# A change to a kernel

A Trainium2 kernel in raw Bass. Each change is traced through the code before it is run; then its result is given, and at the end why.

## The inputs

From the reference program:

~~~python
kernel_name = 'mk_xattn_ffn_d2_seqx_r8_d4d31c'
~~~

The reference program's inputs, by name, type and shape:

~~~text
x: float32 [16, 128, 128]
ctx_1024: float32 [16, 128, 128]
L0_xattn_Wq: float32 [128, 8]
L0_xattn_bq: float32 [8]
L0_xattn_Wout: float32 [128, 128]
L0_xattn_bout: float32 [128]
L0_ffn_fc1_A: float32 [32, 128, 64]
L0_ffn_fc1_B: float32 [32, 64, 512]
L0_ffn_fc2_A: float32 [32, 512, 64]
L0_ffn_fc2_B: float32 [32, 64, 128]
L0_ffn_fc1_logits: float32 [32]
L0_ffn_fc2_logits: float32 [32]
L1_xattn_Wq: float32 [128, 128]
L1_xattn_bq: float32 [128]
L1_xattn_Wk: float32 [128, 128]
L1_xattn_bk: float32 [128]
L1_xattn_Wv: float32 [128, 128]
L1_xattn_bv: float32 [128]
L1_xattn_Wo: float32 [128, 128]
L1_xattn_bo: float32 [128]
L1_ffn_w_r1: float32 [128, 32]
L1_ffn_b_r1: float32 [32]
L1_ffn_w_r2: float32 [32, 8]
L1_ffn_b_r2: float32 [8]
L1_ffn_w_h1: float32 [128, 32]
L1_ffn_b_h1: float32 [32]
L1_ffn_w_h2: float32 [32, 1]
L1_ffn_b_h2: float32 [1]
L1_ffn_expert_w1: float32 [8, 256, 64]
L1_ffn_expert_b1: float32 [8, 64]
L1_ffn_expert_w2: float32 [8, 64, 384]
L1_ffn_expert_b2: float32 [8, 384]
L1_ffn_w_s1: float32 [256, 64]
L1_ffn_b_s1: float32 [64]
L1_ffn_w_s2: float32 [64, 384]
L1_ffn_b_s2: float32 [384]
L1_ffn_shared_weight: float32 []
L1_ffn_w_f1: float32 [128, 256]
L1_ffn_b_f1: float32 [256]
L1_ffn_w_f2: float32 [256, 128]
L1_ffn_b_f2: float32 [128]
L1_ffn_integration_weight: float32 [128]
L1_ffn_mu: float32 [128]
~~~

## The kernel

This version passes the check below. Parts that the changes do not touch are left out, as marked.

~~~python
import numpy as np
import concourse.bass as bass
from concourse import mybir
from contextlib import ExitStack
B, S, D = 16, 128, 128
T = B * S
CH = 512
NCH = T // CH
BPC = CH // S
DH, HEADS = 8, 16
NF = S // 2 + 1
TOPK = int(2 * np.log(256))
PRIM, RANK, FF = 32, 64, 512
KC = PRIM * RANK // 128
FT = FF // 128
E, H, HT = 8, 64, 4
ITER = 2
EPS = 1e-5
NEG = -3.0e38
ORDER = (0, 7, 1, 2, 3, 4, 5, 6)
TILES = ((0, None), (1, 0), (1, 1), (2, 0), (2, 1), (3, 0), (3, 1))
NT = len(TILES)
PACK_A = [("wv", 128, D), ("wq8", 128, DH), ("bq8", 128, DH), ("log1", 128, PRIM), ("log2", 128, PRIM),
          ("wout", 128, D), ("cl", 128, NF), ("sl", 128, NF), ("cf", NF, S), ("sf", NF, S),
          ("a1", NF, 1), ("a2", NF, 1), ("bout", 128, 1), ("ident", 128, 128),
          ("bk", 128, 1), ("wk", 128, D), ("wo", 128, D), ("bv", 128, 1), ("bo", 128, 1)]
VK = D + DH
VB = CH // VK
VG = -(-B // VB)
PACK_B = [("ew1", 128, 2 * E * H), ("ws1", 128, 4 * H), ("wq", 128, D), ("bq", 128, 1),
          ("wr1", 128, 32), ("br1", 32, 1), ("wr2", 33, E), ("wh1", 128, 32), ("bh1", 32, 1),
          ("wh2", 32, 1), ("bh2", 128, 1), ("eb1", 128, HT), ("bs1", 128, 1), ("wf1", 128, 2 * D), ("bf1", 128, 2),
          ("wf2", 128, 2 * D), ("bf2", 128, 1), ("iw", 128, 1), ("mu", 128, 1), ("sw", 128, 1),
          ("tile_expert", 128, HT), ("bias_expert", 128, 1), ("iota", 128, E),
          ("sel_e", 128, 3), ("bs2", 128, 3)]
PACK_C = [("ew2", 128, HT * 3 * D), ("ws2", 128, 3 * D), ("eb2", 128, 3 * D)]
def columns(layout):
    at, out = 0, {}
    for name, rows, cols in layout:
        out[name] = (rows, at, cols)
        at += cols
    return out, at
def build(nc, d_xtok, d_xT, d_ctxT, d_packA, d_packB, d_packC, d_a1, d_b1, d_a2, d_b2, d_out):
    F, BF, U32 = mybir.dt.float32, mybir.dt.bfloat16, mybir.dt.uint32
    FR = mybir.dt.float32r
    ALU, ACT, AX = mybir.AluOpType, mybir.ActivationFunctionType, mybir.AxisListType
# ... lines 47 to 49 left out
    SCALE = 1.0 / float(np.sqrt(np.float32(D)))
    ctx = ExitStack()
    with ctx:
        def sb(name, shape, dt=F):
            return ctx.enter_context(nc.sbuf_tensor(name, shape, dt))
        sems = {}
        def sem(name):
            if name not in sems:
                sems[name] = ctx.enter_context(nc.semaphore(name))
            return sems[name]
# ... lines 60 to 73 left out
        PIECE = KC * 128
        ring_at = nc.sbuf_base
        ring = sb("ring", [128, 5 * PIECE])
        def b1_piece(i):
            return ring[:, i * PIECE:(i + 1) * PIECE].rearrange("p (k n) -> p k n", n=FF)
        def a2_piece(f):
            at = (f + 4) % 5
            return ring[:, at * PIECE:(at + 1) * PIECE].rearrange("p (k n) -> p k n", k=KC)
        KP = PIECE // FF
        def A(name, a=0, b=None):
            r, at, n = colA[name]
            return pA[0:r, at + a:at + (n if b is None else b)]
        def W(name, a=0, b=None):
            r, at, n = colB[name]
            return pB[0:r, at + a:at + (n if b is None else b)]
        ps = ctx.enter_context(nc.psum_tensor("ps", [128, 8 * CH], F))
        bank = [ps[:, i * CH:(i + 1) * CH] for i in range(8)]
# ... lines 91 to 143 left out
        eq = sb("eq", [128, BPC, E])
        tif = sb("tif", [128, B, 2])
        rt = sb("rt", [128, 7, B])
        pq_2 = sb("pq", [128, 2, 2 * BPC])
        sq_2 = sb("sq", [128, 2, 2 * BPC])
        swc = sb("swc", [128, 4])
        cf2 = sb("cf2", [128, 2, B])
        IDX0 = 14 * CH
        idx = ring[:, IDX0:IDX0 + T].bitcast(BF).rearrange("p (c a n) -> p c a n", c=NCH, a=2)
        m72 = xtok_f[:, 0:T // 2].bitcast(BF)
        cb = hB_f[:, :].rearrange("p (c a n) -> p c a n", c=NCH, a=2)
        bp_e = sb("bp_e", [128, 3 * D], BF)
        bs2h = sb("bs2h", [128, 3])
        piece = xtok_f[:, 0:9 * D].bitcast(BF).rearrange("p (q n) -> p q n", q=3)
        brem = ctxT[:, 2 * CH:2 * CH + 6 * D]
        iwh = sb("iwh", [128, 1])
        bfi = sb("bfi", [128, 1])
        bh2h = sb("bh2h", [128, 1])
        vT = a1_f
        hid_f = sb("hid", [128, HT * CH])
        hid = hid_f[:, :].rearrange("p (f n) -> p f n", f=HT)
        hs = wz[:, 2 * CH:3 * CH]
        hsh = sb("hsh", [128, 2, CH], FR)
        hm = (wz[:, 0:2 * CH].rearrange("p (k n) -> p k n", k=2),
              ring[:, IDX0 + T:IDX0 + T + 2 * CH].rearrange("p (k n) -> p k n", k=2))
# ... lines 169 to 171 left out
        def C(name):
            r, at, n = colC[name]
            return packC[0:r, at:at + n]
        hm_odd = nc.alloc_sbuf_tensor_at("hm_odd", [128, 2, NT, CH], FR, offset=ring_at)
        ew2_hi = sb("ew2_hi", [128, HT * 3 * D], FR)
        ew2_lo = sb("ew2_lo", [128, HT * 3 * D], FR)
# ... lines 178 to 180 left out
        def placed(name, cols, at):
            return nc.alloc_sbuf_tensor_at(name, [128, cols], FR, offset=at)[:, :]
        w1x_hi = placed("w1x_hi", W1C, b2_at)
        w1x_lo = placed("w1x_lo", W1C, pB_at + 4 * colB["ew1"][1])
        x_hi, x_lo = (placed(n, CH, xtok_at + 4 * (2 + i) * CH) for i, n in enumerate(("x_hi", "x_lo")))
# ... lines 186 to 194 left out
        res = xT
        def ck(c):
            return slice(c * CH, (c + 1) * CH)
        ident = A("ident")
        block = ctx.enter_context(nc.Block())
        def hid_bank(s, j):
            return bank[(1, 0, 5, 0, 5)[j] if s == 0 else (6, 7)[j % 2]]
        def vk_bank(g):
            return bank[2 + g % 2][:, 0:VB * VK].rearrange("p (b n) -> p b n", b=VB)
        STEPS = ITER * NCH
        ALPHA, BETA, GATE = 0, 1, 2
        def parts(s):
            return (BETA, GATE) if s < NCH else (BETA, ALPHA, GATE)
        def group(s, i):
            return 2 * s + i if s < NCH else 2 * NCH + 3 * (s - NCH) + i
        def group_of(s, part):
            return group(s, parts(s).index(part))
        def owner(n):
            s = next(r for r in range(STEPS) if n < group(r, len(parts(r))))
            return s, parts(s)[n - group(s, 0)]
        LAST = group(STEPS - 1, 2)
        def group_ps(n):
            return ps[:, (n % 2) * 3 * CH:(n % 2 + 1) * 3 * CH].rearrange("p (k n) -> p k n", k=3)
        def masked(s):
            return hm_odd if s % 2 else hm_even
        SLOTS = NCH + 2
        LN = {("ffn", 0): 0, ("ffn", 1): 1}
# ... lines 222 to 226 left out
        def _(sp):
# ... lines 228 to 242 left out
            for c in range(NCH):
                sp.wait_ge(sem("res"), c + 1)
                sp.dma_start(d_out[:, ck(c)], res[:, ck(c)]).then_inc(sem("out"), 16)
            sp.wait_ge(sem("out"), 16 * NCH)
        @block.gpsimd
# ... lines 248 to 263 left out
        def _(act):
# ... lines 265 to 283 left out
            act.wait_ge(sem("negmax"), 1)
            act.activation(ecor[:, 0, :], cor[:, 0, :], ACT.Exp, bias=red[:, 6:7]).then_inc(sem("ecor"), 1)
            act.wait_ge(sem("w1_ps"), 1)
            act.activation(w1[:, :], bank[6][:, :], ACT.Copy).then_inc(sem("w1"), 1)
            act.wait_ge(sem("y_ps"), 1)
            act.activation(yb[:, :], bank[4][:, 0:128], ACT.Identity, bias=A("bout")).then_inc(sem("yb"), 1)
            def ln_evac(which, c, dst):
                act.wait_ge(sem("zt_ps"), LN[which, c] + 1)
                act.activation(dst, bank[6][:, :], ACT.Copy).then_inc(sem("z"), 1)
            def z_ffn(c):
                if c >= 2:
                    act.wait_ge(sem("fh_ps"), FT * (c - 1))
                ln_evac("ffn", c, zT[:, c % 2, :])
            def z_att(c):
                if c >= 1:
                    act.wait_ge(sem("q_ps"), c)
                ln_evac("att", c, z3[:, :])
            def gelus(c, tiles):
                for f in tiles:
                    act.wait_ge(sem("fh_ps"), FT * c + f + 1)
                    if c >= 2:
                        act.wait_ge(sem("fo_ps"), c - 1)
                    act.activation(hB[:, c % 2, f, :], bank[2 + f % 2][:, :], ACT.Gelu_apprx_tanh)\
                        .then_inc(sem("fh"), 1)
            def q_evac(c):
                act.wait_ge(sem("q_ps"), c + 1)
                if c == 0:
                    act.wait_ge(sem("bqs"), 1)
                if c >= 2:
                    act.wait_ge(sem("s_ps"), c - 1)
                act.activation(qT[:, c % 2, :], bank[5][:, :], ACT.Identity, bias=bqs[:, 0:1], scale=SCALE)\
                    .then_inc(sem("q"), 1)
            def exps(c):
                act.wait_ge(sem("nmax"), c + 1)
                if c >= 2:
                    act.wait_ge(sem("pn"), c - 1)
                for j in range(BPC):
                    act.activation(prob[:, c % 2, j, :], bank[7][:, j * S:(j + 1) * S], ACT.Exp,
                                   bias=nmax[:, c % 2, j:j + 1], accum_out=psum_[:, c % 2, j:j + 1])\
                        .then_inc(sem("prob"), 1)
            def r1_gelu(c):
                act.wait_ge(sem("r1_ps"), c + 1)
                if c >= 2:
                    act.wait_ge(sem("lg_ps"), c - 1)
                act.activation(r1[0:32, c % 2, :], bank[4][0:32, :], ACT.Gelu, bias=W("br1"))\
                    .then_inc(sem("r1"), 1)
            def second_exp(c, n=1):
                act.wait_ge(sem("dl"), c + n)
                t = slice(c * BPC, (c + n) * BPC)
                act.activation(rt[:, 6, t], rt[:, 4, t], ACT.Exp).then_inc(sem("de"), 1)
            def expand_evac(c, ba, bb):
                for k in range(2):
                    act.wait_ge(sem("idx_ps"), 2 * c + k + 1)
                    act.activation(idx[:, c, k, :], bank[(ba, bb)[k]][:, :], ACT.Copy)\
                        .then_inc(sem("idx"), 1)
            def weights_evac(c, ba, bb):
                for k in range(2):
                    act.wait_ge(sem("c_ps"), 2 * c + k + 1)
                    act.activation(cb[:, c, k, :], bank[(ba, bb)[k]][:, :], ACT.Copy).then_inc(sem("cb"), 1)
            def hidden_gelus(s, tiles=range(HT + 1)):
                for j in tiles:
                    act.wait_ge(sem("hid_ps"), 5 * s + j + 1)
                    if j == HT:
                        if s >= 1:
                            act.wait_ge(sem("hsl"), s)
                        act.activation(hs, hid_bank(s, HT), ACT.Gelu, bias=W("bs1")).then_inc(sem("hs"), 1)
                        if s >= 2:
                            act.wait_ge(sem("part_ps"), group(s - 1, 0))
                        act.activation(hsh[:, s % 2, :], hid_bank(s, HT), ACT.Gelu, bias=W("bs1"))\
                            .then_inc(sem("hsu"), 1)
                    else:
                        if s >= 1:
                            act.wait_ge(sem("hm") if j else sem("hlo"), HT * (s - 1) + j + 1)
                        act.activation(hid[:, j, :], hid_bank(s, j), ACT.Gelu,
                                       bias=W("eb1", j, j + 1)).then_inc(sem("hid"), 1)
            z_ffn(0)
            gelus(0, (0, 1))
            act.wait_ge(sem("in_C"), 16)
            act.activation(ew2_hi[:, :], C("ew2"), ACT.Copy).then_inc(sem("ew2_hi"), 1)
            act.activation(ws2_hi[:, :], C("ws2"), ACT.Copy).then_inc(sem("ew2_hi"), 1)
            act.wait_ge(sem("w2_ps"), 1)
            act.activation(w2[:, :, :], bank[7][:, :].rearrange("p (a d) -> p a d", a=FT), ACT.Copy)\
                .then_inc(sem("w2"), 1)
            gelus(0, (2, 3))
            z_ffn(1)
            for t in range(SLOTS):
                f, a, q, x = (0 <= t - i < NCH for i in range(4))
                if f and t:
# ... lines 372 to 391 left out
                if t == 1:
                    act.wait_ge(sem("in_B"), 16)
                    act.activation(swc[:, 0:1], W("sw"), ACT.Exp, scale=-1.0).then_inc(sem("swe"), 1)
                    act.activation(w1x_hi, pB[:, colB["ew1"][1]:colB["ew1"][1] + W1C], ACT.Copy)\
                        .then_inc(sem("w1x_hi"), 1)
                if x and t < SLOTS - 1:
                    second_exp(t - 3)
# ... lines 399 to 408 left out
            def state_high(s):
                c = s % NCH
                act.wait_ge(sem("hid_ps"), 5 * s)
                if s >= NCH:
                    act.wait_ge(sem("xi"), c + 1)
                act.activation(x_hi, xi[:, ck(c)], ACT.Copy).then_inc(sem("xhi"), 1)
                if s >= NCH:
                    act.wait_ge(sem("v1"), c + 1)
                    act.activation(v_hi, vT[:, ck(c)], ACT.Copy).then_inc(sem("vhi"), 1)
            def refine1(s):
                for j in range(2):
                    act.wait_ge(sem("f1_ps"), 2 * s + j + 1)
                    if s >= 1:
                        act.wait_ge(sem("f2_ps"), s)
                    act.activation(fh[:, j, :], bank[7 - j], ACT.Gelu, bias=W("bf1", j, j + 1))\
                        .then_inc(sem("fhg"), 1)
            def halt1(s):
                act.wait_ge(sem("h1_ps"), s + 1)
                if s >= 1:
                    act.wait_ge(sem("h2_ps"), s)
                act.activation(h1, bank[7][0:32, :], ACT.Gelu, bias=W("bh1")).then_inc(sem("h1"), 1)
            def refine2(s):
                act.wait_ge(sem("f2_ps"), s + 1)
                if s >= 1:
                    act.wait_ge(sem("xi"), s)
                act.activation(rr, bank[7], ACT.Identity, bias=bfi[:, 0:1], scale=iwh[:, 0:1])\
                    .then_inc(sem("rr"), 1)
                act.wait_ge(sem("h2_ps"), s + 1)
                act.activation(th, bank[6], ACT.Tanh, bias=bh2h[:, 0:1], scale=0.5)\
                    .then_inc(sem("th"), 1)
            def squashed(s, part):
# ... lines 440 to 442 left out
                if part == BETA:
# ... lines 444 to 447 left out
                    act.activation(ne, xi[:, ck(s % NCH)], ACT.Identity, bias=W("mu"), scale=-1.0)\
                        .then_inc(sem("ne"), 1)
                act.wait_ge(sem("part_ps"), n + 1)
                out = (al, bg[:, 0], bg[:, 1])[part]
                f, scale, bias = (ACT.Softplus, 1.0, W("bs2", BETA, BETA + 1)) if part == BETA else \
                    (ACT.Tanh, 0.5, bs2h[:, part:part + 1])
                act.activation(out[:, 0], group_ps(n)[:, 0], f, scale=scale, bias=bias).then_inc(sem("squash"), 1)
                act.activation(out[:, 1:3], group_ps(n)[:, 1:3], f, scale=scale).then_inc(sem("squash"), 1)
            def last_gate():
                n = group_of(STEPS - 1, GATE)
                for k in range(3):
                    act.wait_ge(sem("stream_ps"), k + 1)
                    act.activation(bg[:, 1, k], group_ps(n)[:, k, :], ACT.Tanh, scale=0.5,
                                   bias=0.0 if k else bs2h[:, GATE:GATE + 1]).then_inc(sem("stream"), 1)
            act.wait_ge(sem("consts"), 4)
            for s in range(STEPS):
# ... lines 464 to 490 left out
        def _(dve):
            chain = [0]
            def link(ins):
                chain[0] += 1
                ins.then_inc(sem("dve_chain"), 1)
                dve.wait_ge(sem("dve_chain"), chain[0])
# ... lines 497 to 560 left out
            link(dve.max(m8[:, 0, :], cor[:, 0, :]))
            dve.tensor_scalar(red[:, 6:7], m8[:, 0, 0:1], -1.0, None, ALU.mult).then_inc(sem("negmax"), 1)
            link(dve.match_replace(cor[:, 1, :], m8[:, 0, :], cor[:, 0, :], NEG))
            link(dve.max(m8[:, 1, :], cor[:, 1, :]))
# ... lines 565 to 580 left out
            vc, vs = fr[:, 0, 1, :], fr[:, 1, 1, :]
            dve.tensor_scalar(ab_f[:, 0, :], vs, ws, None, ALU.mult).then_inc(sem("spc"), 1)
            dve.tensor_scalar(ab_f[:, 1, :], vc, ws, None, ALU.mult).then_inc(sem("spc"), 1)
            dve.wait_ge(sem("spc"), 2)
            dve.scalar_tensor_tensor(ab_f[:, 2, :], vc, wc, ab_f[:, 0, :], ALU.mult, ALU.add)\
# ... lines 586 to 598 left out
            def ln_stats(which, c):
                n = LN[which, c]
                t = bank[n % 2]
                dve.wait_ge(sem("tok_ps"), n + 1)
                for j in range(BPC):
                    dve.bn_stats(lst[:, n % 2, j, :], t[:, j * D:(j + 1) * D]).then_inc(sem("lst"), 1)
                for j in range(BPC):
                    dve.wait_ge(sem("lst"), BPC * n + j + 1)
                    dve.bn_aggr(lmv[:, n % 2, j, :], lst[:, n % 2, j, :]).then_inc(sem("lmv"), 1)
                dve.wait_ge(sem("lmv"), BPC * (n + 1))
                dve.tensor_scalar(lve[:, n % 2, :], lmv[:, n % 2, :, 1], EPS, None, ALU.add)\
                    .then_inc(sem("lve"), 1)
            def ln_scale(which, c):
                n = LN[which, c]
                t = bank[n % 2]
                dve.wait_ge(sem("lrs"), n + 1)
                if n >= 2:
                    dve.wait_ge(sem("zt_ps"), n - 1)
                for j in range(BPC):
                    dve.tensor_scalar(ztok[:, n % 2, j, :], t[:, j * D:(j + 1) * D], lmv[:, n % 2, j, 0:1],
                                      lrs[:, n % 2, j:j + 1], ALU.subtract, ALU.mult)\
                        .then_inc(sem("ztok"), 1)
            def ffn_add(c):
                dve.wait_ge(sem("fo_ps"), c + 1)
                dve.tensor_tensor(xT[:, ck(c)], bank[4][:, :], xT[:, ck(c)], ALU.add)\
                    .then_inc(sem("x2"), 1)
            def att_max(c):
                dve.wait_ge(sem("s_ps"), c + 1)
                dve.tensor_reduce(nmax[:, c % 2, :], bank[7][:, :].rearrange("p (b k) -> p b k", b=BPC),
                                  AX.X, ALU.max, negate=True).then_inc(sem("nmax"), 1)
            def att_norm(c):
                dve.wait_ge(sem("prob"), BPC * (c + 1))
                link(dve.reciprocal(prec[:, c % 2, :], psum_[:, c % 2, :]))
                if c >= 2:
                    dve.wait_ge(sem("pt_ps"), c - 1)
                dve.tensor_tensor(pn[:, c % 2], prob[:, c % 2],
                                  prec[:, c % 2, :].unsqueeze(2).to_broadcast([128, BPC, S]), ALU.mult)\
                    .then_inc(sem("pn"), 1)
            def att_pt(c):
                dve.wait_ge(sem("pt_ps"), c + 1)
                if c >= 2:
                    dve.wait_ge(sem("o_ps"), c - 1)
                dve.tensor_copy(pT[:, c % 2], bank[5][:, :].rearrange("p (b k) -> p b k", b=BPC))\
                    .then_inc(sem("pT"), 1)
            def att_add(c):
                dve.wait_ge(sem("o_ps"), c + 1)
                dve.scalar_tensor_tensor(xT[:, ck(c)], bank[7][:, :], bvo[:, 0:1], xT[:, ck(c)],
                                         ALU.add, ALU.add).then_inc(sem("x3"), 1)
            def route(c):
                t = slice(c * BPC, (c + 1) * BPC)
                iota = W("iota").unsqueeze(1).to_broadcast([128, BPC, E])
                def spread(i):
                    return rt[:, i, t].unsqueeze(2).to_broadcast([128, BPC, E])
                dve.wait_ge(sem("lg_ps"), c + 1)
                dve.tensor_copy(lg[:, t, :], bank[4][:, 0:BPC * E].rearrange("p (b e) -> p b e", b=BPC))\
                    .then_inc(sem("lg"), 1)
                dve.wait_ge(sem("lg"), c + 1)
                link(dve.tensor_reduce(rt[:, 0, t], lg[:, t, :], AX.X, ALU.max))
                link(dve.tensor_tensor(eq[:, :, :], lg[:, t, :], spread(0), ALU.is_equal))
                link(dve.tensor_tensor(eq[:, :, :], eq[:, :, :], iota, ALU.mult))
                link(dve.tensor_reduce(rt[:, 1, t], eq[:, :, :], AX.X, ALU.min))
                link(dve.tensor_tensor(eq[:, :, :], iota, spread(1), ALU.is_equal))
                link(dve.scalar_tensor_tensor(lg[:, t, :], eq[:, :, :], NEG, lg[:, t, :], ALU.mult, ALU.add))
                link(dve.tensor_reduce(rt[:, 2, t], lg[:, t, :], AX.X, ALU.max))
                dve.tensor_tensor(rt[:, 4, t], rt[:, 2, t], rt[:, 0, t], ALU.subtract).then_inc(sem("dl"), 1)
                link(dve.tensor_tensor(eq[:, :, :], lg[:, t, :], spread(2), ALU.is_equal))
                link(dve.tensor_tensor(eq[:, :, :], eq[:, :, :], iota, ALU.mult))
                link(dve.tensor_reduce(rt[:, 3, t], eq[:, :, :], AX.X, ALU.min))
                dve.tensor_tensor(tif[:, t, 0], rt[:, 1, t], rt[:, 3, t], ALU.min).then_inc(sem("tif"), 1)
                dve.tensor_tensor(tif[:, t, 1], rt[:, 1, t], rt[:, 3, t], ALU.max).then_inc(sem("tif"), 1)
                link(dve.tensor_tensor(rt[:, 5, t], rt[:, 1, t], rt[:, 3, t], ALU.is_lt))
            def weigh(c, n=1):
                t = slice(c * BPC, (c + n) * BPC)
                pq, sq = pq_2[:, :, 0:n * BPC], sq_2[:, :, 0:n * BPC]
                dve.wait_ge(sem("de"), c + 1)
                link(dve.tensor_scalar(pq[:, 1, :], rt[:, 6, t], 1.0, None, ALU.add))
                link(dve.reciprocal(pq[:, 0, :], pq[:, 1, :]))
                link(dve.tensor_tensor(pq[:, 1, :], rt[:, 6, t], pq[:, 0, :], ALU.mult))
                link(dve.tensor_scalar(pq[:, :, :], pq[:, :, :], swc[:, 3:4], None, ALU.mult))
                link(dve.tensor_tensor(sq[:, :, :], pq[:, :, :],
                                       rt[:, 5, t].unsqueeze(1).to_broadcast([128, 2, n * BPC]), ALU.mult))
                link(dve.tensor_tensor(pq[:, :, :], pq[:, :, :], sq[:, :, :], ALU.subtract))
                for k in range(2):
                    dve.tensor_tensor(cf2[:, k, t], sq[:, k, :], pq[:, 1 - k, :], ALU.add)\
                        .then_inc(sem("cf2"), 1)
            def slot_masks(c):
                dve.wait_ge(sem("idx"), 2 * c + 2)
                for k in range(2):
                    p = slice(64 * k, 64 * k + 64)
                    dve.tensor_scalar(m72[p, ck(c)], idx[p, c, k, :], W("bias_expert")[p], None, ALU.is_equal)\
                        .then_inc(sem("m72"), 1)
            def kept(s, j):
                c = s % NCH
                dve.wait_ge(sem("hid"), HT * s + j + 1)
                if j == 0:
                    dve.wait_ge(sem("idx"), 2 * (c + 1))
                    for k in range(2):
                        p = slice(64 * k, 64 * k + 64)
                        dve.scalar_tensor_tensor(hid[p, 0, :], idx[p, c, k, :], W("tile_expert", 0, 1)[p],
                                                 hid[p, 0, :], ALU.is_equal, ALU.mult)\
                            .then_inc(sem("hm" if k else "hm_half"), 1)
                else:
                    if s >= 1 or j == 3:
                        dve.wait_ge(sem("hlo"), HT * s + (0, -1, 2)[j - 1])
                    dve.scalar_tensor_tensor(hm[j % 2], idx[:, c, :, :], W("tile_expert", j, j + 1),
                                             hid[:, j, :].unsqueeze(1).to_broadcast([128, 2, CH]),
                                             ALU.is_equal, ALU.mult).then_inc(sem("hm"), 1)
            def lower(s, j):
                out = masked(s)
                dve.wait_ge(sem("hm"), HT * s + j + 1)
                if j == 0:
                    dve.wait_ge(sem("hm_half"), s + 1)
                    if s >= 2:
                        dve.wait_ge(sem("part_ps"), group(s - 1, 0))
                dve.tensor_copy(out[:, 0, 2 * j - 1:2 * j + 1, :] if j else out[:, 0, 0, :],
                                hm[j % 2] if j else hid[:, 0, :]).then_inc(sem("hhi"), 1)
                dve.wait_ge(sem("hhi"), HT * s + j + 1)
                if j:
                    i = slice(2 * j - 1, 2 * j + 1)
                    dve.tensor_tensor(out[:, 1, i, :], hm[j % 2], out[:, 0, i, :].bitcast(F), ALU.subtract)\
                        .then_inc(sem("hlo"), 1)
                else:
                    dve.tensor_tensor(out[:, 1, 0, :], hid[:, 0, :], out[:, 0, 0, :].bitcast(F), ALU.subtract)\
                        .then_inc(sem("hlo"), 1)
            def state_split(s):
                c = s % NCH
                if s >= 1:
                    dve.wait_ge(sem("hid_ps"), 5 * s)
                if s < 2:
                    dve.tensor_copy(x_hi, xi[:, ck(c)]).then_inc(sem("xhi"), 1)
                dve.wait_ge(sem("xhi"), s + 1)
                dve.tensor_tensor(x_lo, xi[:, ck(c)], x_hi.bitcast(F), ALU.subtract).then_inc(sem("xlo"), 1)
                if s >= NCH:
                    dve.wait_ge(sem("vhi"), c + 1)
                    dve.tensor_tensor(v_lo, vT[:, ck(c)], v_hi.bitcast(F), ALU.subtract).then_inc(sem("vlo"), 1)
            def hidden_masked(s, next_state):
                kept(s, 0)
                kept(s, 1)
                if s == 1:
                    weigh(NCH - 2, 2)
                kept(s, 2)
                if next_state:
                    state_split(s + 1)
                lower(s, 0)
                lower(s, 1)
                kept(s, 3)
                lower(s, 2)
                shared_halves(s)
                lower(s, 3)
            def shared_halves(s):
                dve.wait_ge(sem("hs"), s + 1)
                dve.wait_ge(sem("hsu"), s + 1)
                dve.tensor_tensor(hsh[64:128, s % 2, :], hs[64:128, :], hsh[64:128, s % 2, :].bitcast(F),
                                  ALU.subtract).then_inc(sem("hsl"), 1)
            ln_stats("ffn", 0)
            ln_scale("ffn", 0)
            def consts():
                dve.wait_ge(sem("in_B"), 16)
                dve.tensor_scalar(bqs[:, :], W("bq"), SCALE, None, ALU.mult).then_inc(sem("bqs"), 1)
                dve.tensor_scalar(iwh[:, :], W("iw"), 0.5, None, ALU.mult).then_inc(sem("consts"), 1)
                dve.tensor_scalar(bfi[:, :], W("bf2"), W("iw"), 0.5, ALU.mult, ALU.mult).then_inc(sem("consts"), 1)
                dve.tensor_scalar(bh2h[:, :], W("bh2"), 0.5, None, ALU.mult).then_inc(sem("consts"), 1)
                dve.tensor_scalar(bs2h[:, :], W("bs2"), 0.5, None, ALU.mult).then_inc(sem("consts"), 1)
            def shared_share():
                dve.wait_ge(sem("swe"), 1)
                link(dve.tensor_scalar(swc[:, 1:2], swc[:, 0:1], 1.0, None, ALU.add))
                link(dve.reciprocal(swc[:, 2:3], swc[:, 1:2]))
                link(dve.tensor_scalar(swc[:, 3:4], swc[:, 2:3], -1.0, 1.0, ALU.mult, ALU.add))
            def bias_parts():
                dve.wait_ge(sem("in_C"), 16)
                bias, sel = C("eb2"), "sel_e"
                link(dve.tensor_copy(piece[:, 0, 0:3 * D], bias))
                link(dve.tensor_tensor(brem[:, 0:3 * D], bias, piece[:, 0, 0:3 * D], ALU.subtract))
                link(dve.tensor_copy(piece[:, 1, 0:3 * D], brem[:, 0:3 * D]))
                link(dve.tensor_tensor(brem[:, 3 * D:6 * D], brem[:, 0:3 * D], piece[:, 1, 0:3 * D],
# ... lines 774 to 778 left out
                dve.scalar_tensor_tensor(bp_e[:, :], piece[:, 2, 0:3 * D], W(sel, 2, 3), bp_e[:, :],
                                         ALU.mult, ALU.add).then_inc(sem("bp"), 1)
            def weights_low():
                dve.wait_ge(sem("ew2_hi"), 2)
                dve.tensor_tensor(ew2_lo[:, :], C("ew2"), ew2_hi[:, :].bitcast(F), ALU.subtract)\
                    .then_inc(sem("ew2_lo"), 1)
                dve.tensor_tensor(ws2_lo[:, :], C("ws2"), ws2_hi[:, :].bitcast(F), ALU.subtract)\
                    .then_inc(sem("ew2_lo"), 1)
            consts()
            ln_stats("ffn", 1)
# ... lines 789 to 791 left out
            for t in range(SLOTS):
# ... lines 793 to 818 left out
                if t == 2:
                    shared_share()
                    dve.wait_ge(sem("w1x_hi"), 1)
                    dve.tensor_tensor(w1x_lo, pB[:, colB["ew1"][1]:colB["ew1"][1] + W1C],
                                      w1x_hi.bitcast(F), ALU.subtract).then_inc(sem("w1x_lo"), 1)
                if a:
                    att_pt(t - 1)
                if t == 3:
                    dve.wait_ge(sem("z"), LN["rt", 0] + 1)
                    state_split(0)
                if f:
                    ln_stats("att", t)
                if q and t < SLOTS - 1:
                    route(t - 2)
                if t == SLOTS - 2:
                    kept(0, 0)
                if f:
                    ln_scale("att", t)
            kept(0, 2)
            lower(0, 1)
            kept(0, 3)
            state_split(1)
            lower(0, 2)
            shared_halves(0)
            lower(0, 3)
            route(NCH - 1)
            dve.wait_ge(sem("consts"), 4)
            def stepped(s):
                c, it2 = s % NCH, s >= NCH
                x, v = xi[:, ck(c)], vT[:, ck(c)]
                def thrice(a):
                    return a.unsqueeze(1).to_broadcast([128, 3, CH])
# ... lines 851 to 892 left out
            def refine(s):
                c = s % NCH
                dve.wait_ge(sem("rr"), s + 1)
                dve.wait_ge(sem("th"), s + 1)
                link(dve.scalar_tensor_tensor(rr, th, 1.0, rr, ALU.add, ALU.mult))
                dve.tensor_tensor(xi[:, ck(c)], xi[:, ck(c)], rr, ALU.add).then_inc(sem("xi"), 1)
                if s >= NCH:
                    dve.wait_ge(sem("xi"), s + 1)
                    dve.tensor_tensor(res[:, ck(c)], xi[:, ck(c)], xT[:, ck(c)], ALU.add)\
                        .then_inc(sem("res"), 1)
# ... lines 903 to 916 left out
        def _(pe):
            def mm(out, lhsT, rhs, start=True, stop=True):
                return pe.matmul(out, lhsT, rhs, start=start, stop=stop)
# ... lines 920 to 939 left out
            for c in range(NCH):
                if c >= 2:
                    pe.wait_ge(sem("k"), c - 1)
                if c == 1:
                    pe.wait_ge(sem("bvo"), 1)
                mm(bank[6 + c % 2][:, :], A("wk"), ctxT[:, ck(c)]).then_inc(sem("k_ps"), 1)
            pe.wait_ge(sem("in_x"), 16)
            for b in range(B):
                last = mm(bank[0][:, b * DH:(b + 1) * DH], xT[:, b * S:(b + 1) * S], A("wq8"))
            last.then_inc(sem("q8_ps"), 1)
            def compose_w1(i):
                pe.wait_ge(sem(f"in_b1_{i}"), 16)
                for k in range(i * KP, (i + 1) * KP):
                    last = mm(bank[6][:, :], a1[:, k, :], b1_piece(i)[:, k % KP, :],
                              start=k == 0, stop=k == KC - 1)
                last.then_inc(sem("w1_ps" if i == KC // KP - 1 else "w1_piece"), 1)
            pe.wait_ge(sem("a1s"), 1)
            pe.wait_ge(sem("k"), NCH)
# ... lines 958 to 964 left out
            mm(bank[5][0:NF, 0:128], reB[:, 0, :], A("cf"), stop=False)
            mm(bank[5][0:NF, 0:128], reB[:, 1, :], A("sf"), start=False).then_inc(sem("cor_ps"), 1)
            compose_w1(2)
            compose_w1(3)
            pe.wait_ge(sem("abf"), 2)
            pe.wait_ge(sem("cw"), 1)
            mm(bank[4][:, 0:128], cw[:, 0, :], ab_f[:, 2, :], stop=False)
            mm(bank[4][:, 0:128], cw[:, 1, :], ab_f[:, 3, :], start=False).then_inc(sem("y_ps"), 1)
            def compose_w2(f):
                pe.wait_ge(sem(f"in_a2_{f}"), 16)
                for k in range(KC):
                    last = mm(bank[7][:, f * D:(f + 1) * D], a2_piece(f)[:, k, :], b2[:, k, :],
                              start=k == 0, stop=k == KC - 1)
                if f == FT - 1:
                    last.then_inc(sem("w2_ps"), 1)
            def ln_tok(which, c, ready):
                n = LN[which, c]
                pe.wait_ge(sem(ready), c + 1)
                if n >= 2:
                    pe.wait_ge(sem("ztok"), BPC * (n - 1))
                for j in range(BPC):
                    t = c * BPC + j
                    last = pe.transpose(bank[n % 2][:, j * 128:(j + 1) * 128], xT[:, t * 128:(t + 1) * 128],
                                        ident)
                last.then_inc(sem("tok_ps"), 1)
            def ln_zt(which, c):
                n = LN[which, c]
                pe.wait_ge(sem("ztok"), BPC * (n + 1))
                if n == 0:
                    pe.wait_ge(sem("w1"), 1)
                else:
                    pe.wait_ge(sem("z"), n)
                for j in range(BPC):
                    last = pe.transpose(bank[6][:, j * 128:(j + 1) * 128], ztok[:, n % 2, j, :], ident)
                last.then_inc(sem("zt_ps"), 1)
            def ffn_up(c, tiles):
                pe.wait_ge(sem("z"), LN["ffn", c] + 1)
                for f in tiles:
                    n = FT * c + f
                    if n >= 2:
                        pe.wait_ge(sem("fh"), n - 1)
                    mm(bank[2 + f % 2][:, :], w1[:, f * 128:(f + 1) * 128], zT[:, c % 2, :])\
                        .then_inc(sem("fh_ps"), 1)
            def ffn_down(c, tiles):
                if c >= 1:
                    pe.wait_ge(sem("x2"), c)
                if c >= 3:
                    pe.wait_ge(sem("lg"), c - 2)
                for f in tiles:
                    pe.wait_ge(sem("fh"), FT * c + f + 1)
                    last = mm(bank[4][:, :], w2[:, f, :], hB[:, c % 2, f, :],
                              start=f == 0, stop=f == FT - 1)
                if f == FT - 1:
                    last.then_inc(sem("fo_ps"), 1)
            def q_proj(c):
                pe.wait_ge(sem("z"), LN["att", c] + 1)
                if c >= 1:
                    pe.wait_ge(sem("pT"), c)
                mm(bank[5][:, :], W("wq"), z3[:, :]).then_inc(sem("q_ps"), 1)
            def scores(c):
                pe.wait_ge(sem("q"), c + 1)
                if c >= 1:
                    pe.wait_ge(sem("x3"), c)
                for j in range(BPC):
                    b = c * BPC + j
                    last = mm(bank[7][:, j * S:(j + 1) * S], qT[:, c % 2, j * S:(j + 1) * S],
                              kT[:, b * S:(b + 1) * S])
                last.then_inc(sem("s_ps"), 1)
            def probs_t(c):
                pe.wait_ge(sem("pn"), c + 1)
                for j in range(BPC):
                    last = pe.transpose(bank[5][:, j * S:(j + 1) * S], pn[:, c % 2, j, :], ident)
                last.then_inc(sem("pt_ps"), 1)
            def att_v(c):
                pe.wait_ge(sem("pT"), c + 1)
                for j in range(BPC):
                    b = c * BPC + j
                    last = mm(bank[7][:, j * S:(j + 1) * S], vtok[:, b, :], pT[:, c % 2, j, :])
                last.then_inc(sem("o_ps"), 1)
            def router1(c):
                pe.wait_ge(sem("z"), LN["rt", c] + 1)
                pe.wait_ge(sem("x2"), min(c + 3, NCH))
                if c >= 1:
                    pe.wait_ge(sem("lg"), c)
                mm(bank[4][0:32, :], W("wr1"), xi[:, ck(c)]).then_inc(sem("r1_ps"), 1)
            def router2(c):
                pe.wait_ge(sem("r1"), c + 1)
                for j in range(BPC):
                    last = mm(bank[4][:, j * E:(j + 1) * E], r1[:, c % 2, j * 128:(j + 1) * 128], W("wr2"))
                last.then_inc(sem("lg_ps"), 1)
            def expand(c, ba, bb):
                pe.wait_ge(sem("tif"), 2 * c + 2)
                for k in range(2):
                    for j in range(BPC):
                        t = c * BPC + j
                        last = pe.transpose(bank[(ba, bb)[k]][:, j * 128:(j + 1) * 128],
                                            tif[:, t, k:k + 1].to_broadcast([128, 128]), ident)
                    last.then_inc(sem("idx_ps"), 1)
            def expand_weights(c, ba, bb):
                pe.wait_ge(sem("cf2"), 2 * (min(c, NCH - 2) + 1))
                for k in range(2):
                    pe.wait_ge(sem("idx"), 2 * c + k + 1)
                    for j in range(BPC):
                        t = c * BPC + j
                        last = pe.transpose(bank[(ba, bb)[k]][:, j * 128:(j + 1) * 128],
                                            cf2[:, k, t:t + 1].to_broadcast([128, 128]), ident)
                    last.then_inc(sem("c_ps"), 1)
            def hidden(s, tiles=range(HT + 1)):
# ... lines 1073 to 1077 left out
                for j in tiles:
# ... lines 1079 to 1081 left out
                    elif j >= 2:
                        pe.wait_ge(sem("hid"), HT * s + j - 1)
                    elif s == 0:
                        pe.wait_ge(sem("ztok"), BPC * (LN[("rt", NCH - 2) if j else ("att", NCH - 1)] + 1))
                    elif s == 2:
                        pe.wait_ge(sem("cb"), 2 * (NCH - 1))
                    elif s >= 3:
                        if j == 0:
                            pe.wait_ge(sem("fhg"), 2 * (s - 2))
                        else:
                            pe.wait_ge(sem("h1"), s - 2)
                    out, w = hid_bank(s, j), slice(o, o + 128)
                    mm(out, w1x_hi[:, w], x_hi, stop=False)
                    mm(out, w1x_lo[:, w], x_hi, start=False, stop=False)
                    last = mm(out, w1x_hi[:, w], x_lo, start=False, stop=not it2)
                    if it2:
                        w = slice(o + wd, o + wd + 128)
                        mm(out, w1x_hi[:, w], v_hi, start=False, stop=False)
                        mm(out, w1x_lo[:, w], v_hi, start=False, stop=False)
                        last = mm(out, w1x_hi[:, w], v_lo, start=False)
                    last.then_inc(sem("hid_ps"), 1)
            pe.wait_ge(sem("cw"), 1)
            pe.wait_ge(sem("v"), VG)
            pe.wait_ge(sem("b2s"), 1)
            compose_w2(0)
# ... lines 1107 to 1116 left out
            for t in range(SLOTS):
# ... lines 1118 to 1141 left out
                if t == SLOTS - 1:
                    pe.wait_ge(sem("hid"), 1)
                if q:
                    ln_tok("rt", t - 2, "x3")
# ... lines 1146 to 1180 left out
            pe.wait_ge(sem("x2"), NCH)
            pe.wait_ge(sem("bp"), 1)
            pe.wait_ge(sem("ew2_lo"), 2)
            def controls(s, part, between=None):
                c = s % NCH
                n = group_of(s, part)
# ... lines 1187 to 1191 left out
                def weights(w, j):
                    return w[:, j * 3 * D + part * D:j * 3 * D + (part + 1) * D]
                if n >= 2:
                    pe.wait_ge(sem("squash"), 2 * (n - 1))
                pe.wait_ge(sem("m72"), 2 * (c + 1))
                pe.wait_ge(sem("hsl"), s + 1)
                pe.wait_ge(sem("hlo"), HT * s + 1)
                w_hi, w_lo = weights(ew2_hi, 0), weights(ew2_lo, 0)
                mm(lo, bp_e[top, o], m72[top, ck(c)], stop=False)
# ... lines 1201 to 1211 left out
                for i in (1, 3, 5, 2, 4, 6) if n == LAST else range(1, NT):
                    j, k = TILES[i]
                    if i == 4 and between:
                        between()
                    pe.wait_ge(sem("hlo"), HT * s + j + 1)
                    out = hi if k else lo
                    mm(out, weights(ew2_hi, j), m[:, 0, i, :], start=False, stop=False)
# ... lines 1219 to 1222 left out
                if n != LAST:
                    last.then_inc(sem("part_ps"), 1)
            def refine_a(s):
                pe.wait_ge(sem("xn"), s + 1)
                for j in range(2):
                    if s >= 1:
                        pe.wait_ge(sem("th" if j else "rr"), s)
                    else:
                        pe.wait_ge(sem("cb"), 2 * NCH - 1 + j)
                    mm(bank[7 - j], W("wf1", j * 128, (j + 1) * 128), xn).then_inc(sem("f1_ps"), 1)
            def halt_a(s):
                pe.wait_ge(sem("fhg"), 2 * s + 1)
                mm(bank[7][0:32, :], W("wh1"), xn).then_inc(sem("h1_ps"), 1)
            def refine_b(s):
                pe.wait_ge(sem("fhg"), 2 * s + 2)
                pe.wait_ge(sem("h1"), s + 1)
                if s + 3 < STEPS:
                    pe.wait_ge(sem("hid"), HT * (s + 4))
                for j in range(2):
                    last = mm(bank[7], W("wf2", j * 128, (j + 1) * 128), fh[:, j, :],
                              start=j == 0, stop=j == 1)
                last.then_inc(sem("f2_ps"), 1)
                if s + 3 < STEPS:
                    pe.wait_ge(sem("hsu"), s + 4)
                mm(bank[6], W("wh2").to_broadcast([32, 128]), h1).then_inc(sem("h2_ps"), 1)
            for s in range(STEPS):
                if s + 1 < STEPS:
# ... lines 1250 to 1252 left out
                def weights_3():
                    pe.wait_ge(sem("hid"), 3 * HT)
                    pe.wait_ge(sem("hsu"), 3)
                    expand_weights(NCH - 1, 7, 6)
                def weights_2():
                    pe.wait_ge(sem("idx"), 2 * NCH)
                    expand_weights(NCH - 2, 7, 6)
                def halt():
                    halt_a(s - 1)
                controls(s, BETA, weights_3 if s == 1 else None)
                if s == 0:
                    pe.wait_ge(sem("hid"), 2 * HT)
                    pe.wait_ge(sem("hsu"), 2)
                    expand(NCH - 1, 7, 6)
# ... lines 1267 to 1276 left out
def kernel(**inputs):
    import concourse.bacc as bacc
    from concourse.bass_utils import run_bass_kernel_spmd
    f32 = np.float32
    g = {k: np.asarray(v) for k, v in inputs.items()}
    def col(a, rows=128):
        return np.ascontiguousarray(a.reshape(-1, rows).T)
    def rep(a):
        return np.ascontiguousarray(np.broadcast_to(a.reshape(1, -1), (128, a.size)))
    f = np.arange(NF)[:, None]
    n = np.arange(S)[None, :]
    ang = 2 * np.pi * ((f * n) % S) / S
    twice = np.where((f == 0) | (f == S // 2), 1.0, 2.0)
    shape_only = {"cl": np.cos(ang).T, "sl": np.sin(ang).T, "cf": np.cos(ang), "sf": np.sin(ang),
                  "a1": twice / (S * B * DH), "a2": twice / S, "ident": np.eye(128),
              "iota": np.broadcast_to(np.arange(E)[None, :] - E, (128, E)),
              "tile_expert": np.repeat(np.array(ORDER).reshape(HT, 2).T - E, H, axis=0),
              "bias_expert": np.where(np.arange(128) % 64 < 3 * E, np.arange(128) % E - E, 1)[:, None],
              "sel_e": np.arange(128)[:, None] % 64 // E == np.arange(3)[None, :]}
    shape_only = {k: v.astype(f32) for k, v in shape_only.items()}
    def thrice(a, starts):
        out = np.zeros((128, a.shape[1]), f32)
        for start in starts:
            for q in range(3):
                out[start + q * a.shape[0]:start + (q + 1) * a.shape[0]] = a
        return out
    def halves(a):
        return np.concatenate([a, a], axis=-1)
# ... lines 1305 to 1315 left out
        eb1=col(x("expert_b1")[order]),
# ... lines 1317 to 1323 left out
    def pack(layout):
        at, total = columns(layout)
        out = np.zeros((128, total), f32)
        for name, (rows, a, cols) in at.items():
            out[0:rows, a:a + cols] = parts[name]
        return out
    def rows(a):
        return np.ascontiguousarray(a.reshape(KC, 128, -1).transpose(1, 0, 2))
# ... lines 1332 to 1343 left out
    args = [nc.dram_tensor(k, a.shape, mybir.dt.from_np(a.dtype), kind="ExternalInput").ap()
            for k, a in arrays.items()]
    out = nc.dram_tensor("outT", (D, T), mybir.dt.float32, kind="ExternalOutput").ap()
# ... lines 1347 to 1351 left out
~~~

## The check

Each version is built for the chip and then run in the instruction-level simulator with its race detector on. The run must end, and the outputs must be finite and agree with the reference within bounds. A version can fail by a data race, a semaphore race, a deadlock, NaN or inf, wrong values, a read of memory that it has not written, or a refusal by the build. The simulator fills memory that was never written with NaN and refuses most reads of bytes that still belong to an earlier tile. The race detector takes semaphore waits and drains, with what follows from them, as order. Queue order serves between TensorE's matmuls and transposes, except in the row-tile case below; on another engine it does not order a compute instruction's write after an earlier compute instruction's read, whatever the distance. It also counts as data races, when nothing orders them, two engines on one PSUM bank and 32-partition quadrant, reads included; two matmuls from different row tiles of one tiling mode into one bank and quadrant; and two Pool instructions in which different Q7 cores both read or both write the same 16 partitions, the cores being counted from each operand's start partition. A wait on an engine's compute instruction covers its earlier compute instructions. Most reads of SBUF or PSUM bytes last written under another tensor's name are refused, padding included.

## Change 1, to the kernel above

~~~diff
--- before.py
+++ after.py
@@ -31,7 +31,7 @@
           ("wr1", 128, 32), ("br1", 32, 1), ("wr2", 33, E), ("wh1", 128, 32), ("bh1", 32, 1),
           ("wh2", 32, 1), ("bh2", 128, 1), ("eb1", 128, HT), ("bs1", 128, 1), ("wf1", 128, 2 * D), ("bf1", 128, 2),
           ("wf2", 128, 2 * D), ("bf2", 128, 1), ("iw", 128, 1), ("mu", 128, 1), ("sw", 128, 1),
-          ("tile_expert", 128, HT), ("bias_expert", 128, 1), ("iota", 128, E),
+          ("tile_expert", 128, HT), ("bias_expert", 128, 1), ("iota", 128, E), ("others", 128, 128),
           ("sel_e", 128, 3), ("bs2", 128, 3)]
 PACK_C = [("ew2", 128, HT * 3 * D), ("ws2", 128, 3 * D), ("eb2", 128, 3 * D)]
 def columns(layout):
@@ -153,6 +153,7 @@
         m72 = xtok_f[:, 0:T // 2].bitcast(BF)
         cb = hB_f[:, :].rearrange("p (c a n) -> p c a n", c=NCH, a=2)
         bp_e = sb("bp_e", [128, 3 * D], BF)
+        others = sb("others", [128, 128], BF)
         bs2h = sb("bs2h", [128, 3])
         piece = xtok_f[:, 0:9 * D].bitcast(BF).rearrange("p (q n) -> p q n", q=3)
         brem = ctxT[:, 2 * CH:2 * CH + 6 * D]
@@ -353,9 +354,17 @@
                             .then_inc(sem("hsu"), 1)
                     else:
                         if s >= 1:
-                            act.wait_ge(sem("hm") if j else sem("hlo"), HT * (s - 1) + j + 1)
+                            act.wait_ge(sem("hm") if j else sem("hlo"), (HT - 1) * (s - 1) + j if j else HT * (s - 1) + 1)
                         act.activation(hid[:, j, :], hid_bank(s, j), ACT.Gelu,
                                        bias=W("eb1", j, j + 1)).then_inc(sem("hid"), 1)
+                        if j == 0:
+                            if s == 0:
+                                act.wait_ge(sem("bp"), 1)
+                                act.wait_ge(sem("ew2_lo"), 2)
+                            if s >= 2:
+                                act.wait_ge(sem("part_ps"), group(s - 1, 0))
+                            act.activation(masked(s)[:, 0, 0, :], hid_bank(s, 0), ACT.Gelu,
+                                           bias=W("eb1", 0, 1)).then_inc(sem("hhi_0"), 1)
             z_ffn(0)
             gelus(0, (0, 1))
             act.wait_ge(sem("in_C"), 16)
@@ -690,31 +699,25 @@
             def kept(s, j):
                 c = s % NCH
                 dve.wait_ge(sem("hid"), HT * s + j + 1)
-                if j == 0:
+                if j == 1:
                     dve.wait_ge(sem("idx"), 2 * (c + 1))
-                    for k in range(2):
-                        p = slice(64 * k, 64 * k + 64)
-                        dve.scalar_tensor_tensor(hid[p, 0, :], idx[p, c, k, :], W("tile_expert", 0, 1)[p],
-                                                 hid[p, 0, :], ALU.is_equal, ALU.mult)\
-                            .then_inc(sem("hm" if k else "hm_half"), 1)
-                else:
-                    if s >= 1 or j == 3:
-                        dve.wait_ge(sem("hlo"), HT * s + (0, -1, 2)[j - 1])
-                    dve.scalar_tensor_tensor(hm[j % 2], idx[:, c, :, :], W("tile_expert", j, j + 1),
-                                             hid[:, j, :].unsqueeze(1).to_broadcast([128, 2, CH]),
-                                             ALU.is_equal, ALU.mult).then_inc(sem("hm"), 1)
+                if s >= 1 or j == 3:
+                    dve.wait_ge(sem("hlo"), HT * s + (0, -1, 2)[j - 1])
+                dve.scalar_tensor_tensor(hm[j % 2], idx[:, c, :, :], W("tile_expert", j, j + 1),
+                                         hid[:, j, :].unsqueeze(1).to_broadcast([128, 2, CH]),
+                                         ALU.is_equal, ALU.mult).then_inc(sem("hm"), 1)
             def lower(s, j):
                 out = masked(s)
-                dve.wait_ge(sem("hm"), HT * s + j + 1)
                 if j == 0:
-                    dve.wait_ge(sem("hm_half"), s + 1)
+                    dve.wait_ge(sem("hid"), HT * s + 1)
+                    dve.wait_ge(sem("hhi_0"), s + 1)
                     if s >= 2:
                         dve.wait_ge(sem("part_ps"), group(s - 1, 0))
-                dve.tensor_copy(out[:, 0, 2 * j - 1:2 * j + 1, :] if j else out[:, 0, 0, :],
-                                hm[j % 2] if j else hid[:, 0, :]).then_inc(sem("hhi"), 1)
-                dve.wait_ge(sem("hhi"), HT * s + j + 1)
                 if j:
                     i = slice(2 * j - 1, 2 * j + 1)
+                    dve.wait_ge(sem("hm"), (HT - 1) * s + j)
+                    dve.tensor_copy(out[:, 0, i, :], hm[j % 2]).then_inc(sem("hhi"), 1)
+                    dve.wait_ge(sem("hhi"), (HT - 1) * s + j)
                     dve.tensor_tensor(out[:, 1, i, :], hm[j % 2], out[:, 0, i, :].bitcast(F), ALU.subtract)\
                         .then_inc(sem("hlo"), 1)
                 else:
@@ -732,7 +735,6 @@
                     dve.wait_ge(sem("vhi"), c + 1)
                     dve.tensor_tensor(v_lo, vT[:, ck(c)], v_hi.bitcast(F), ALU.subtract).then_inc(sem("vlo"), 1)
             def hidden_masked(s, next_state):
-                kept(s, 0)
                 kept(s, 1)
                 if s == 1:
                     weigh(NCH - 2, 2)
@@ -758,6 +760,7 @@
                 dve.tensor_scalar(iwh[:, :], W("iw"), 0.5, None, ALU.mult).then_inc(sem("consts"), 1)
                 dve.tensor_scalar(bfi[:, :], W("bf2"), W("iw"), 0.5, ALU.mult, ALU.mult).then_inc(sem("consts"), 1)
                 dve.tensor_scalar(bh2h[:, :], W("bh2"), 0.5, None, ALU.mult).then_inc(sem("consts"), 1)
+                dve.tensor_copy(others[:, :], W("others")).then_inc(sem("others"), 1)
                 dve.tensor_scalar(bs2h[:, :], W("bs2"), 0.5, None, ALU.mult).then_inc(sem("consts"), 1)
             def shared_share():
                 dve.wait_ge(sem("swe"), 1)
@@ -830,8 +833,6 @@
                     ln_stats("att", t)
                 if q and t < SLOTS - 1:
                     route(t - 2)
-                if t == SLOTS - 2:
-                    kept(0, 0)
                 if f:
                     ln_scale("att", t)
             kept(0, 2)
@@ -1091,7 +1092,11 @@
                         else:
                             pe.wait_ge(sem("h1"), s - 2)
                     out, w = hid_bank(s, j), slice(o, o + 128)
-                    mm(out, w1x_hi[:, w], x_hi, stop=False)
+                    if j == 0:
+                        pe.wait_ge(sem("others"), 1)
+                        pe.wait_ge(sem("m72"), 2 * (c + 1))
+                        mm(out, others[:, :], m72[:, ck(c)], stop=False)
+                    mm(out, w1x_hi[:, w], x_hi, start=j > 0, stop=False)
                     mm(out, w1x_lo[:, w], x_hi, start=False, stop=False)
                     last = mm(out, w1x_hi[:, w], x_lo, start=False, stop=not it2)
                     if it2:
@@ -1286,9 +1291,12 @@
     f = np.arange(NF)[:, None]
     n = np.arange(S)[None, :]
     ang = 2 * np.pi * ((f * n) % S) / S
+    k, m = np.arange(128)[:, None], np.arange(128)[None, :]
     twice = np.where((f == 0) | (f == S // 2), 1.0, 2.0)
     shape_only = {"cl": np.cos(ang).T, "sl": np.sin(ang).T, "cf": np.cos(ang), "sf": np.sin(ang),
                   "a1": twice / (S * B * DH), "a2": twice / S, "ident": np.eye(128),
+              "others": np.where((k < E) & (m < 64) & (k != ORDER[0]) | (k >= 64) & (k < 64 + E) & (m >= 64)
+                                 & (k != 64 + ORDER[1]), -1e30, 0.0),
               "iota": np.broadcast_to(np.arange(E)[None, :] - E, (128, E)),
               "tile_expert": np.repeat(np.array(ORDER).reshape(HT, 2).T - E, H, axis=0),
               "bias_expert": np.where(np.arange(128) % 64 < 3 * E, np.arange(128) % E - E, 1)[:, None],
~~~

### Trace

1. Hunks, in order.
- PACK_B gains `("others", 128, 128)`, so pB grows by 512 bytes per partition and the columns of `sel_e` and `bs2` shift.
- New SBUF tensor `others`, [128,128] BF, 256 bytes per partition.
- ACT `hidden_gelus`: the `hm` threshold goes from 4 to 3 per step. A second Gelu reads `hid_bank(s, 0)` into `masked(s)[:, 0, 0, :]` and increments `hhi_0`.
- DVE `kept`: the j == 0 form goes, with `hm_half`. The `idx` wait moves to j == 1.
- DVE `lower`: for j == 0 the copy goes and it waits on `hid` and `hhi_0`. `hm` and `hhi` count 3 per step.
- `hidden_masked` and the t == SLOTS - 2 block lose `kept(s, 0)`.
- `consts` fills `others` and increments `others`.
- PE `hidden`: for j == 0 a bf16 matmul of `others` by `m72[:, ck(c)]` opens the group. It waits on `others` and `m72`.
- Host: the `others` table, and new names `k, m`.

2. Does the arithmetic still mask tile 0? TILES[0] is `(0, None)`: rows m < 64 are expert ORDER[0] = 0 and rows m >= 64 are expert ORDER[1] = 7. `bias_expert` gives rows 0..7 the values -8..-1, and rows 64..71 the same. So m72 row k (k < 8) is 1 where the smaller chosen index is k, and row 64+k where the larger is k. `others` holds -1e30 at k < 8, k != 0, m < 64, and at 64..71 except 71, m >= 64. Expert 0, if chosen, is always the smaller index, and expert 7 always the larger. Chosen tokens get +0 exactly; the rest get -1e30, which bf16 holds in range, and Gelu there tends to zero. The mask means the same as the old `is_equal` form.

3. Is the group well formed? `mm(out, others[:, :], m72[:, ck(c)], stop=False)` starts it, and the next has `start=j > 0`, False for j == 0. For j > 0 the start is unchanged. Both new operands are in SBUF with K = 128 and N = 512 in one bank. Legal shapes.

4. Semaphore counts. `hm` now has three increments per step, j = 1..3. ACT for s = 1, j = 1 waits for (3)(0)+1 = 1, which is kept(0,1). For s = 2, j = 3 it waits for 3+3 = 6, kept(1,3). For s = 7, j = 3: 18+3 = 21. `lower(s, j)` waits `hm` 3s + j and then `hhi` 3s + j, the copy just issued. `hlo` stays at four per step, so `HT * (s - 1) + 1` for j = 0 is lower(s-1, 0). Every printed count agrees.

5. Who writes `others` before PE reads it? The DVE copy does, after `in_B`, and PE waits `others` 1. Host rows come through `parts`; the join of `shape_only` into `parts` is left out. The names `k, m` are overwritten harmlessly by later comprehensions and loops.

6. Does `m72` lie over x_hi? m72 takes xtok_f fp32 columns 0..1023; x_hi starts at 2*CH = 1024. No overlap. The calls of `slot_masks` are left out, so whether the new `m72` wait can hang hidden(s, 0) cannot be judged from the printed lines.

7. Can the added ACT write meet readers of the masked buffer? For s >= 2 it waits `part_ps` at `group(s - 1, 0)`, as `lower` did. After that PE has finished the earlier groups of step s-2, which used the same parity. For s = 1, `hm_odd` lies on ring columns 0..7167; ACT has waited `w1_ps` and `w2_ps` long before, and those follow all printed PE reads of the pieces. `idx` begins at column 14*CH = 7168. The placement of `hm_even` is left out.

8. Now the bank that the added Gelu reads. For s >= 1 `hid_bank(s, j)` is `(6, 7)[j % 2]`: j = 0 has bank 6, j = 1 bank 7, j = 2 bank 6. ACT issues, for s = 1:
- Gelu bank 6 to `hid[:, 0, :]`, `.then_inc(sem("hid"), 1)`, making hid 5;
- Gelu bank 6 to `masked(1)[:, 0, 0, :]`, `.then_inc(sem("hhi_0"), 1)`.

The question is what holds PE from writing tile 2 into bank 6 until the second Gelu is done.

9. PE's printed wait for j = 2 is `elif j >= 2: pe.wait_ge(sem("hid"), HT * s + j - 1)`. With s = 1, j = 2 that is hid >= 5, met by the first Gelu. The second comes later on the ACT queue, and a wait covers only earlier instructions. PE then runs `mm(out, w1x_hi[:, w], x_hi, start=j > 0, stop=False)`, overwriting all of bank 6 while ACT may still read it. Only `lower(s, 0)` on DVE waits on `hhi_0`.

10. Might another PE wait close it? The new ones, `others` and `m72`, come at j == 0 before the bank is even filled. The waits before controls name `hlo` at HT*s + 1 for the current s, while the hidden tiles are those of s + 1, so they do not reach hhi_0 of s + 1. The three lines 1079 to 1081 are left out; they are unchanged by the diff, so they cannot name `hhi_0`, which is new. For tile HT, which also has two Gelus on one bank, `weights_3` and `refine_b` wait on `hsu`; no such wait exists for tile 0.

11. Middle trip, s = 2: the second Gelu first waits `part_ps` at group(1, 0) = 2. PE needs only hid >= 9 for j = 2. Last trip, s = 7: hid >= 29, again met by the first Gelu. For s = 0 tile 0 has bank 1 while tiles 1..4 use 0, 5, 0, 5; controls waits `hlo` 1, which follows lower(0, 0) and `hhi_0`, so that trip closes. The fault begins at s = 1.

12. The skill's PSUM page says that a TensorE write and a ScalarE read in one bank and quadrant at once is an error and the hardware does not arbitrate. Here the same bytes are also overwritten, so the read may take tile 2's partial values.

13. Space: growth is 768 bytes per partition and the total cannot be formed.

14. Weighing: masks, counts and operands hold. The unordered pair is ACT's second read of bank 6 against PE's tile-2 write, present in every step from s = 1 and unordered on every schedule. A hang through the unseen place of `slot_masks`, or wrong values from the race, rank below. The forecast is a data race on PSUM bank 6.

Verdict before the run: it fails with a data race (chance of passing: 5 in 100).

### Result

The version failed with a data race.

~~~text
PsumBankConflict: PSUM bank conflict (core 0): PE WRITE(ps) and the earlier Activation READ(ps) both use PSUM bank 6, partitions 0-31, and nothing orders them: the earlier instruction is Activation instruction #95 and engine PE is only synchronized with Activation instructions through #94.
Prior Instruction I-328 : ACT Activation out=[dt.float32r@hm_odd_50_set:[[7168, 128], [1, 512]]] in=[dt.float32@ps_set+3072:[[4096, 128], [1, 512]], dt.float32@pB_set+1485:[[2155, 128], [1, 1]], 1, 0] func=ActivationFunctionType.Gelu  update:S[hhi_0]++1
Current Instruction I-2416 :  PE Matmult wait:S[hid]>=5 out=[dt.float32@ps_set+3072:[[4096, 128], [1, 512]]] in=[dt.float32r@x_hi_53_set:[[512, 128], [1, 512]], dt.float32r@w1x_hi_51_set+256:[[1280, 128], [1, 128]]] start_tensor_calc=True stop_tensor_calc=False tile_size=(128, 128) tile_position=(0, 0) 
~~~

## Trying a fix

Steps 8 and 9 found it: Activation #95 is the second Gelu at s = 1, reading bank 6; PE's S[hid]>=5 covers only #94. PE must wait for `hhi_0`. The printed `hid` 1 wait before `ln_tok("rt", ...)` likewise misses the second Gelu on bank 1.

~~~diff
--- before.py
+++ after.py
@@ -1083,4 +1083,6 @@
                     elif j >= 2:
                         pe.wait_ge(sem("hid"), HT * s + j - 1)
+                        if s >= 1 and j == 2:
+                            pe.wait_ge(sem("hhi_0"), s + 1)
                     elif s == 0:
                         pe.wait_ge(sem("ztok"), BPC * (LN[("rt", NCH - 2) if j else ("att", NCH - 1)] + 1))
@@ -1147,4 +1149,5 @@
                 if t == SLOTS - 1:
                     pe.wait_ge(sem("hid"), 1)
+                    pe.wait_ge(sem("hhi_0"), 1)
                 if q:
                     ln_tok("rt", t - 2, "x3")
~~~

`hhi_0` rises once per step, so s + 1 means that the second Gelu has finished reading bank 6. Tile 3's `hid` wait already implies that Gelu, so the new wait should not close a cycle. The wait for 1 guards bank 1. No space is added. The main risk is a later hang through the unseen `slot_masks` calls, or another race that this failure hid. Chance of passing: 66 in 100.

The patched version passed the check.

The run confirms that the `s + 1` wait cures the race; the patched version was not run on a chip. The change stays whole. The `hhi_0` 1 wait has no run of its own. That `ln_tok("rt", ...)` writes bank 1 there is a guess at left-out entries of `LN`, so this hunk is not proven and may add order.

## Why change 1 failed

The rule comes from the check's text: a wait on an engine's compute instruction covers its earlier compute instructions, not later ones, and two engines on one PSUM bank and quadrant need an order. Before the change, tile 0's bank had one ScalarE reader, and that reader raised `hid`. A chip could give wrong results too: the Trainium skill's PSUM page says that a colliding read mostly returns wrong data.

The trace in hindsight. Steps 8 to 11 decided it for the reported pair. Step 11's sentence that the s = 0 trip closes weighs only controls, not the transposes of `ln_tok("rt", ...)`; whether those meet tile 0's bank rests on left-out entries of `LN`. Step 5 has a false sentence, with no weight in the verdict: it says that later comprehensions and loops overwrite `k, m`, but a Python 3 comprehension binds its own names, and no printed loop in `kernel` rebinds either name. Step 10 reasons soundly that unchanged unseen lines cannot wait on `hhi_0`, a semaphore that the change introduces. Step 6's open doubt, a hang from the unseen place of `slot_masks`, is settled for the simulator, since the patched version keeps the `m72` wait. The join of `others` into `parts` and the -1e30 mask through Gelu also stand in the patched version.

To carry over. When a change adds a second reader of a PSUM bank on one engine, check that a wait of the bank's next writer covers the last of those readers in queue order, whether that reader, a later compute instruction or drain of its engine, or an instruction that has waited for either raises the semaphore.
